# A change to a kernel

A Trainium2 kernel in raw Bass. Each change is traced through the code before it is run; then its result is given, and at the end why.

## The inputs

From the reference program:

~~~python
kernel_name = 'mk_recurrent_d1_jaxref_r4_8a3611'
~~~

The reference program's inputs, by name, type and shape:

~~~text
L0_attn_x: float32 [1, 4096, 256]
L0_attn_time_decay: float32 [256]
L0_attn_time_first: float32 [256]
L0_attn_time_mix_k: float32 [1, 1, 256]
L0_attn_time_mix_v: float32 [1, 1, 256]
L0_attn_time_mix_r: float32 [1, 1, 256]
L0_attn_Wk: float32 [256, 256]
L0_attn_Wv: float32 [256, 256]
L0_attn_Wr: float32 [256, 256]
L0_attn_Wo: float32 [256, 256]
L0_ffn_cn_w1: float32 [256, 256]
L0_ffn_cn_b1: float32 [256]
L0_ffn_cn_w2: float32 [256, 128]
L0_ffn_cn_b2: float32 [128]
L0_ffn_cn_w3: float32 [128, 64]
L0_ffn_cn_b3: float32 [64]
L0_ffn_cn_w4: float32 [64, 1]
L0_ffn_cn_b4: float32 [1]
L0_ffn_gc_w1: float32 [256, 128]
L0_ffn_gc_b1: float32 [128]
L0_ffn_gc_w2: float32 [128, 64]
L0_ffn_gc_b2: float32 [64]
L0_ffn_gc_w3: float32 [64, 1]
L0_ffn_gc_b3: float32 [1]
L0_ffn_adaptive_range: float32 [1]
~~~

## The kernel

This version passes the check below. Parts that the changes do not touch are left out, as marked.

~~~python
from contextlib import ExitStack
import concourse.bass as bass
from concourse import mybir
F32 = mybir.dt.float32
F32R = mybir.dt.float32r
ALU = mybir.AluOpType
ACT = mybir.ActivationFunctionType
AX_X = mybir.AxisListType.X
P = 128
EXP_LN_SET = "natural_log_exp_and_others"
LN_EPS = 1e-5
NEG_INF = -1e38
BASE_COUPLING = 0.1
CYCLES = 3
AHEAD = CYCLES
NET_LAG = (-AHEAD, 0, 1)
MIX_LAG = -1
WKV_LAG = 0
Y_LAG = 1
OUT_LAG = 2
TANH_RING = AHEAD + 1
DECAY, FIRST, MIX, CN_B1, CN_B2, CN_B3, CN_B4, GC_B1, GC_B2, GC_B3, RANGE, SIGN, NVEC = (
    0, 2, 4, 10, 12, 13, 14, 15, 16, 17, 18, 19, 20)
class Slot:
    def __init__(self, tiles, base, reg=None):
        self.tiles, self.base, self.reg = tiles, base, reg
    def live(self, lag):
        return 0 <= self.base - lag < self.tiles
    def count(self, lag, per_tile, k=0):
        const = per_tile * (self.base - lag) + k
        if self.reg is None:
            return max(0, min(const, per_tile * self.tiles))
        assert const > 0
        return self.reg * per_tile + const
    def round(self, chain, per_round, k=0):
        const = per_round * (self.base - max(NET_LAG[chain], 0) + 1) + k
        return const if self.reg is None else self.reg * per_round + const
    def tile(self, lag):
        return self.base - lag if self.reg is None else self.reg + (self.base - lag)
def rwkv_coupled_ffn(nc, x, vec, wk_t, wv_t, wr_t, wo_t, cn_w1, cn_w2, cn_w3, cn_w4, gc_w1, gc_w2, gc_w3, out):
    T, C = x.shape
    M = C // P
    TN = 512
    NT = T // TN
    SUB = TN // P
    D2 = cn_w2.shape[1]
    D3 = cn_w3.shape[1]
    SLOTS = NT + OUT_LAG
    LOOPS = ((OUT_LAG + 1, NT - AHEAD), (NT - AHEAD, NT + MIX_LAG))
# ... lines 50 to 52 left out
    with ExitStack() as ctx:
        def sb(name, *shape):
            return ctx.enter_context(nc.sbuf_tensor(name, [P, *shape], F32))
        def sb_split(name, *shape):
            return [ctx.enter_context(nc.sbuf_tensor(f"{name}_{part}", [P, *shape], F32R))
                    for part in ("high", "low")]
        def sem(name):
            return ctx.enter_context(nc.semaphore(name))
# ... lines 61 to 95 left out
        kv = sb("kv", 2, M, TN)
        r_tanh = sb("r_tanh", M, TN)
        rel = sb("rel", M, TN)
        ex = sb("ex", 4, M, TN)
        STATE_Y, TOKEN_Y, STATE_W, TOKEN_W = range(4)
# ... lines 101 to 115 left out
        o_tanh = sb("o_tanh", SUB, C)
        gate = sb("gate", SUB, C)
        resid = sb("resid", SUB, C)
        w_g1 = y[:, :, 0:D2]
        last_resid = mixed[:, 0, :, :].rearrange("p m t -> p (m t)").rearrange("p (s c) -> p s c", c=C)
        XS = 4
        x_stage = ex[:, :, :, :].rearrange("p a m t -> p a (m t)").rearrange("p a (s c) -> p a s c", c=C)
        xn_stage = kv[:, :, :, :].rearrange("p a m t -> p a (m t)").rearrange("p a (s c) -> p a s c", c=C)
        ps = ctx.enter_context(nc.psum_tensor("ps", [P, 8, TN], F32))
        KVR_BANK = 2 * CYCLES
        GLOBAL_BANK = 2
        def banks_by_token(first):
            return ps[:, first:first + 2, :].rearrange("p b t -> p (b t)").rearrange("p (s c) -> p s c", c=C)
        tok = banks_by_token(KVR_BANK)
# ... lines 130 to 165 left out
        s_relu = sem("output_exponents_done")
# ... lines 167 to 185 left out
        s_g1 = [sem(f"h1_done_{c}") for c in range(CYCLES)]
        s_g2 = [sem(f"h2_done_{c}") for c in range(CYCLES)]
        s_g3 = [sem(f"h3_done_{c}") for c in range(CYCLES)]
        s_th = [sem(f"tanh_done_{c}") for c in range(CYCLES)]
        s_cs = [sem(f"coupling_done_{c}") for c in range(CYCLES)]
        s_mul = [sem(f"turn_done_{c}") for c in range(CYCLES)]
        s_st = [sem(f"state_done_{c}") for c in range(CYCLES)]
        s_tp = sem("out_transposed")
        s_ot = sem("o_tanh_done")
        s_gate = sem("gate_done")
        s_proj = sem("out_projected")
        s_z = sem("gated_done")
        s_xr = sem("residual_loaded")
        s_xl = sem("last_residual_loaded")
        s_add = sem("sum_done")
        s_out = sem("out_stored")
        def last_round(chain, per_round, k):
            assert chain == 1
            return per_round * (NT + 1) + k
        def half_tile(h):
            return slice(h * TN // 2, (h + 1) * TN // 2)
        NET_ORDER = (2, 0, 1)
        def run_slots(eng, slot_body, drain=None):
            for j in range(LOOPS[0][0]):
                slot_body(Slot(NT, j))
            for first, end in LOOPS:
                with eng.Fori(0, end - first) as i:
                    slot_body(Slot(NT, first, i))
            if drain:
                drain(*(Slot(NT, j) for j in range(LOOPS[-1][1], SLOTS)))
            else:
                for j in range(LOOPS[-1][1], SLOTS):
                    slot_body(Slot(NT, j))
        def xt_cols(slot, lag, first=1):
            if slot.reg is None:
                at = (slot.base - lag) * TN + first
                return xt[:, :, at:at + TN]
            return xt[:, :, bass.ds(slot.reg * TN + ((slot.base - lag) * TN + first), TN)]
        def coupling_of(s, lag):
            if s.reg is None:
                return tanh_0[:, s.tile(lag) % TANH_RING, :]
            return tanh_0[:, :, :].rearrange("p r t -> p (r t)")[
                :, bass.ds((s.tile(lag) % TANH_RING) * TN, TN)]
        def is_last(s, lag):
            return s.reg is None and s.tile(lag) == NT - 1
        def wkv_of(s, lag):
            return num if is_last(s, lag) else y
        def reciprocal_of(s):
            return den if is_last(s, Y_LAG) else rec
        def projected_tile(s):
            return banks_by_token(4) if is_last(s, OUT_LAG) else tok
        def turned_tile(s):
            if s.live(NET_LAG[0]):
                return tok
            return banks_by_token(0)
        def prologue_cols(t):
            return xt[:, :, 1 + t * TN:1 + (t + 1) * TN]
        def source(slot, cycle, lag):
            return xt_cols(slot, lag) if cycle == 0 else state[cycle - 1][:, :, :]
        MIX_AFTER = 2
        PROLOGUE_NET = {1: [(0, 0)], 2: [(0, 1)], 3: [(0, 2)], 4: [(1, 0)], 5: [(1, 1)], 6: [(1, 2)],
                        7: [(2, 0), (2, 1), (2, 2)]}
        block = ctx.enter_context(nc.Block())
        @block.sync
        def _(sp):
            def rows(w):
                return w.rearrange("(k p) n -> p k n", p=P)
            def load_x(g):
                if g >= XS:
                    sp.wait_ge(s_xn_v, g - XS + 1)
                    sp.wait_ge(s_xn_s, 2 * (g - XS + 1))
                    sp.wait_ge(s_xn_p, g - XS + 1)
                sp.dma_start(x_stage[:, g % XS, :, :], x_tiles[g]).then_inc(s_x[g % XS], 16)
            def load_w(dst, src, loaded):
                sp.dma_start(dst, src).then_inc(loaded, 16)
            for h in range(2):
                sp.dma_start(x_stage[:, 0, 2 * h:2 * h + 2, :], x_tiles[0, :, 2 * h:2 * h + 2, :]
                             ).then_inc(s_x0[h], 16)
            sp.dma_start(vecs[:, :], vec).then_inc(s_vec, 16)
            load_x(1)
            load_w(w_c1[:, :, :], rows(cn_w1), s_wc)
            load_x(2)
            load_w(w_c2[:, :, :], rows(cn_w2), s_wc)
            load_x(3)
            load_w(w_c3[:, :], cn_w3, s_wc)
            load_w(w_c4[0:D3, :], cn_w4, s_wc)
            load_x(4)
            load_w(w_g1[:, :, :], rows(gc_w1), s_wg)
            load_w(w_g2[:, :], gc_w2, s_wg)
            load_w(w_g3[0:D3, :], gc_w3, s_wg)
            load_x(5)
            for i, w in enumerate((wk_t, wv_t, wr_t)):
                load_w(w_kvr[:, i, :, :], rows(w), s_wt)
            load_x(6)
            load_w(w_o[:, :, :], rows(wo_t), s_wt)
            load_x(7)
            def slot_body(s):
                if s.live(OUT_LAG):
                    sp.wait_ge(s_out, s.count(OUT_LAG, 16))
                    sp.dma_start(resid[:, :, :], x_tiles[s.tile(OUT_LAG)]).then_inc(s_xr, 16)
                    sp.wait_ge(s_add, s.count(OUT_LAG, 1, 1))
                    sp.dma_start(out_tiles[s.tile(OUT_LAG)], resid[:, :, :]).then_inc(s_out, 16)
            def drain(a, b, c):
                slot_body(a)
                sp.wait_ge(s_kvr, 6 * NT)
                sp.dma_start(last_resid, x_tiles[NT - 1]).then_inc(s_xl, 16)
                slot_body(b)
                for h in range(2):
                    sp.wait_ge(s_add, NT + h)
                    sp.dma_start(out_tiles[NT - 1, :, 2 * h:2 * h + 2, :],
                                 last_resid[:, 2 * h:2 * h + 2, :]).then_inc(s_out, 16)
            run_slots(sp, slot_body, drain)
            sp.wait_ge(s_out, 16 * (NT + 1))
        @block.gpsimd
        def _(pool):
            nc.gpsimd.memset(ident[:, :], 0.0).then_inc(s_zero, 1)
            pool.wait_ge(s_zero, 1)
            nc.gpsimd.affine_select(out=ident[:, :], in_=ident[:, :], compare_op=ALU.not_equal, fill=1.0,
                                    base=0, pattern=[[-1, P]], channel_multiplier=1).then_inc(s_ident, 1)
            nc.gpsimd.memset(xt[:, :, 0:1], 0.0).then_inc(s_init, 1)
            nc.gpsimd.memset(opq[:, 0, :, 0:1], NEG_INF).then_inc(s_init, 1)
            nc.gpsimd.memset(opq[:, 1:3, :, 0:1], 0.0).then_inc(s_init, 1)
            pool.wait_ge(s_init, 3)
            nc.gpsimd.memset(power[:, :], -0.5).then_inc(s_power, 1)
            pool.wait_ge(s_power, 1)
            def inverse_std(g):
                pool.wait_ge(s_mv, SUB * (g + 1))
                nc.gpsimd.tensor_scalar(var_eps[:, g, :], meanvar[:, g, :, 1], 1.0, LN_EPS, ALU.mult,
                                        ALU.add).then_inc(s_ve, 1)
                pool.wait_ge(s_ve, g + 1)
                nc.gpsimd.tensor_tensor(rstd[:, g, :], var_eps[:, g, :], power[:, :], ALU.pow).then_inc(s_rstd, 1)
            def difference(s):
                if s.live(MIX_LAG):
                    pool.wait_ge(s_mix, s.count(MIX_LAG, 3 * M))
                    nc.gpsimd.tensor_tensor(diff[:, :, :], xt_cols(s, MIX_LAG), xt_cols(s, MIX_LAG, 0),
                                            ALU.subtract).then_inc(s_diff, 1)
            inverse_std(0)
            for g in range(NT):
                if 1 <= g < NT - 1:
                    inverse_std(g + 1)
                pool.wait_ge(s_shift, g + 1)
                if g >= 2:
                    pool.wait_ge(s_xt, M * (g - 1))
                nc.gpsimd.tensor_scalar(xn_stage[:, g % 2, 1, :], x_stage[:, g % XS, 1, :], rstd[:, g, 1:2],
                                        shift[:, g, 1:2], ALU.mult, ALU.add).then_inc(s_xn_p, 1)
                if g == 0:
                    inverse_std(1)
                if g == MIX_AFTER:
                    pool.wait_ge(s_xe, M)
                    difference(Slot(NT, MIX_LAG))
            pool.wait_ge(s_xe, M * NT)
            def slot_body(s):
                difference(s)
                if s.live(OUT_LAG) and s.live(OUT_LAG - 1):
                    pool.wait_ge(s_xr, s.count(OUT_LAG, 16, 16))
                    pool.wait_ge(s_z, s.count(OUT_LAG, 2, 2))
                    nc.gpsimd.tensor_tensor(resid[:, :, :], gate[:, :, :], resid[:, :, :],
                                            ALU.add).then_inc(s_add, 1)
            run_slots(pool, slot_body)
        @block.scalar
        def _(act):
# ... lines 347 to 349 left out
            def gelu1(c, round_start, chunks=range(M)):
                for m in chunks:
                    act.wait_ge(s_h1[c], round_start(c, M, m + 1))
                    nc.scalar.activation(h1[c][:, m, :], ps[:, 2 * c + m, :], ACT.Gelu,
                                         bias=vecs[:, CN_B1 + m:CN_B1 + m + 1]).then_inc(s_g1[c], 1)
            def gelu2(c, round_start):
                act.wait_ge(s_h2[c], round_start(c, 1, 1))
                nc.scalar.activation(h2[c][:, :], ps[:, 2 * c, :], ACT.Gelu,
                                     bias=vecs[:, CN_B2:CN_B2 + 1]).then_inc(s_g2[c], 1)
            def gelu3(c, round_start):
                act.wait_ge(s_h3[c], round_start(c, 1, 1))
                nc.scalar.activation(h3[c][0:D3, :], ps[0:D3, 2 * c + 1, :], ACT.Gelu,
                                     bias=vecs[0:D3, CN_B3:CN_B3 + 1]).then_inc(s_g3[c], 1)
            def tanh_logit(c, round_start, dst):
                act.wait_ge(s_lg[c], round_start(c, 1, 1))
                nc.scalar.activation(dst, ps[:, 2 * c, :], ACT.Tanh, scale=0.5,
                                     bias=half_b4[:, :]).then_inc(s_th[c], 1)
            def prologue_round(c, per_round, k):
                return k
            def normalise(g):
                act.wait_ge(s_shift, g + 1)
                if g >= 2:
                    act.wait_ge(s_xt, M * (g - 1))
                for k in range(SUB // 2, SUB):
                    nc.scalar.activation(xn_stage[:, g % 2, k, :], x_stage[:, g % XS, k, :], ACT.Identity,
                                         bias=shift[:, g, k:k + 1], scale=rstd[:, g, k:k + 1]
                                         ).then_inc(s_xn_s, 1)
            def store_xt(g):
                for m in range(M):
                    act.wait_ge(s_xt, M * g + m + 1)
                    nc.scalar.activation(xt[:, m, 1 + g * TN:1 + (g + 1) * TN], ps[:, KVR_BANK + m, :],
                                         ACT.Identity, accum_out=tile_sums[:, m, g:g + 1]).then_inc(s_xe, 1)
# ... lines 382 to 389 left out
            def store_k(s, m):
                act.wait_ge(s_kvr, s.count(WKV_LAG, 6, m + 1))
                act.wait_ge(s_rel, s.count(WKV_LAG, 1))
                nc.scalar.copy(kv[:, 0, m, :], ps[:, KVR_BANK + m, :]).then_inc(s_kv, 1)
            act.wait_ge(s_gp, 1)
            nc.scalar.activation(g_h1[:, :], ps[:, GLOBAL_BANK, 0:1], ACT.Gelu,
# ... lines 396 to 408 left out
            for c in range(1, CYCLES):
                act.wait_ge(s_th[c], 1)
            def coupling(s, c):
                lag = max(NET_LAG[c], 0)
                if s.live(lag):
                    if c == 0:
                        act.wait_ge(s_th[0], max(1, s.base - AHEAD + 2) + (0 if s.reg is None else s.reg))
                        factor = coupling_of(s, 0)
                    else:
                        act.wait_ge(s_th[c], s.round(c, 1, 1))
                        factor = coup[c][:, :]
                    nc.scalar.activation(factor, factor, ACT.Identity, scale=beta[:, :],
                                         bias=alpha[:, :]).then_inc(s_cs[c], 1)
            def store_v(s, m):
                if s.live(WKV_LAG):
                    act.wait_ge(s_kvr, s.count(WKV_LAG, 6, M + m + 1))
                    act.wait_ge(s_bv, s.count(WKV_LAG, 1))
                    nc.scalar.copy(kv[:, 1, m, :], ps[:, KVR_BANK + m, :]).then_inc(s_kv, 1)
            def log_den(s):
                if s.live(Y_LAG):
                    act.wait_ge(s_den, s.count(Y_LAG, 1, 1))
                    if not is_last(s, Y_LAG):
                        act.wait_ge(s_y, s.count(Y_LAG, 1))
                    nc.scalar.activation(reciprocal_of(s)[:, :, :], den[:, :, :], ACT.Ln).then_inc(s_ln, 1)
            def reciprocal(s):
                if s.live(Y_LAG):
                    act.wait_ge(s_ln, s.count(Y_LAG, 1, 1))
                    nc.scalar.activation(reciprocal_of(s)[:, :, :], reciprocal_of(s)[:, :, :], ACT.Exp,
                                         scale=-1.0).then_inc(s_rec, 1)
            def output_exponents(s):
                if s.live(WKV_LAG):
                    act.wait_ge(s_rel, s.count(WKV_LAG, 1, 1))
                    for m in range(M):
                        nc.scalar.activation(ex[:, STATE_Y, m, :], rel[:, m, :], ACT.Relu, scale=-1.0,
                                             bias=vecs[:, FIRST + m:FIRST + m + 1]).then_inc(s_relu, 1)
                        nc.scalar.activation(ex[:, TOKEN_Y, m, :], rel[:, m, :], ACT.Relu,
                                             bias=neg_first[:, m:m + 1]).then_inc(s_relu, 1)
            def store_r(s):
                if s.live(WKV_LAG):
                    for m in range(M):
                        act.wait_ge(s_kvr, s.count(WKV_LAG, 6, 2 * M + m + 1))
                        act.wait_ge(s_numr, s.count(WKV_LAG, 1))
                        nc.scalar.copy(r_tanh[:, m, :], ps[:, KVR_BANK + m, :]).then_inc(s_r, 1)
            def exponentials(s):
                if s.live(WKV_LAG):
                    for i, (kind, scale) in enumerate(((STATE_W, 1.0), (TOKEN_W, -1.0))):
                        act.wait_ge(s_arg, s.count(WKV_LAG, 2 * M, M * (i + 1)))
                        nc.scalar.activation(ex[:, kind, :, :], ex[:, kind, :, :], ACT.Exp,
                                             scale=scale).then_inc(s_ex, 1)
                    act.wait_ge(s_relu, s.count(WKV_LAG, 2 * M, 2 * M))
                    nc.scalar.activation(ex[:, 0:2, :, :], ex[:, 0:2, :, :], ACT.Exp, scale=-1.0).then_inc(s_ex, 1)
            def tanh_r(s):
                if s.live(WKV_LAG):
                    act.wait_ge(s_r, s.count(WKV_LAG, M, M))
                    nc.scalar.activation(r_tanh[:, :, :], r_tanh[:, :, :], ACT.Tanh, scale=0.5).then_inc(s_rt, 1)
            def tanh_out(s):
                if s.live(OUT_LAG):
                    for h in range(2):
                        act.wait_ge(s_tp, s.count(OUT_LAG, 2, h + 1))
                        act.wait_ge(s_gate, s.count(OUT_LAG, 2))
                        nc.scalar.activation(o_tanh[:, 2 * h:2 * h + 2, :], turned_tile(s)[:, 2 * h:2 * h + 2, :],
                                             ACT.Tanh, scale=0.5).then_inc(s_ot, 1)
            def exp_session(s):
                if s.live(WKV_LAG) or s.live(Y_LAG):
                    nc.scalar.preload_act_table_set(EXP_LN_SET)
                    store_v(s, 0)
                    log_den(s)
                    store_v(s, 1)
                    reciprocal(s)
                    output_exponents(s)
                    store_r(s)
                    exponentials(s)
                    nc.scalar.preload_act_table(ACT.Gelu)
            def slot_body(s):
                nets = [c for c in NET_ORDER if s.live(NET_LAG[c])]
                if s.base > 0:
                    for m in range(M):
                        store_k(s, m)
                coupling(s, 0)
                exp_session(s)
                for c in (2, 0):
                    if c in nets:
                        gelu1(c, s.round)
                tanh_out(s)
                if 1 in nets:
                    gelu1(1, s.round)
                tanh_r(s)
                for layer in (gelu2, gelu3):
                    for c in nets:
                        layer(c, s.round)
                for c in nets:
                    if c == 0:
                        act.wait_ge(s_mul[0], s.count(0, 1))
                    elif s.live(c):
                        act.wait_ge(s_mul[c], s.count(c, 1, 1))
                    tanh_logit(c, s.round, coup[c][:, :] if c else coupling_of(s, NET_LAG[0]))
                for c in (2, 1):
                    coupling(s, c)
            def drain(a, b, c):
# ... lines 508 to 514 left out
                tanh_out(a)
                gelu3(1, a.round)
                gelu2(2, a.round)
                act.wait_ge(s_mul[1], NT - 1)
                tanh_logit(1, a.round, coup[1][:, :])
                coupling(a, 1)
                gelu3(2, a.round)
                exp_session(b)
                gelu1(1, last_round, (0,))
                tanh_r(a)
                act.wait_ge(s_mul[2], NT - 2)
                tanh_logit(2, a.round, coup[2][:, :])
                gelu1(1, last_round, (1,))
                coupling(a, 2)
                gelu2(1, last_round)
                tanh_out(b)
                gelu3(1, last_round)
                act.wait_ge(s_mul[1], NT)
                tanh_logit(1, last_round, coup[1][:, :])
                for h in range(2):
                    act.wait_ge(s_th[1], last_round(1, 1, 1))
                    act.wait_ge(s_mul[2], NT - 1)
                    nc.scalar.activation(coup[2][:, half_tile(h)], coup[1][:, half_tile(h)], ACT.Identity,
                                         scale=beta[:, :], bias=alpha[:, :]).then_inc(s_cs[2], 1)
                tanh_out(c)
            run_slots(act, slot_body, drain)
        @block.vector
        def _(dve):
            V = nc.vector
            dve.wait_ge(s_vec, 16)
            V.tensor_scalar(neg_first[:, :], vecs[:, FIRST:FIRST + M], -1.0, None, ALU.mult).then_inc(s_const, 1)
            V.tensor_scalar(half_b4[:, :], vecs[:, CN_B4:CN_B4 + 1], 0.5, None, ALU.mult).then_inc(s_const, 1)
            V.tensor_scalar(half_g3[:, :], vecs[:, GC_B3:GC_B3 + 1], 0.5, None, ALU.mult).then_inc(s_const, 1)
            V.tensor_tensor(range_sign[:, :], vecs[:, RANGE:RANGE + 1], vecs[:, SIGN:SIGN + 1],
                            ALU.mult).then_inc(s_const, 1)
            V.tensor_scalar(base_sign[:, :], vecs[:, SIGN:SIGN + 1], BASE_COUPLING, None,
                            ALU.mult).then_inc(s_const, 1)
            dve.wait_ge(s_const, 4)
            V.tensor_scalar(beta[:, :], range_sign[:, :], 0.3, None, ALU.mult).then_inc(s_const, 1)
            dve.wait_ge(s_decay, 1)
            V.tensor_scalar(decay[:, :], decay_pos[:, :], -1.0, None, ALU.mult).then_inc(s_const, 1)
            def tile_stats(g):
                if g:
# ... lines 558 to 565 left out
            def tile_shift(g):
                dve.wait_ge(s_rstd, g + 1)
                V.scalar_tensor_tensor(out=shift[:, g, :], in0=meanvar[:, g, :, 0], scalar=-1.0,
                                       in1=rstd[:, g, :], op0=ALU.mult, op1=ALU.mult).then_inc(s_shift, 1)
            def mix(s, projections=range(3)):
                if s.live(MIX_LAG):
                    prev = xt_cols(s, MIX_LAG, 0)
                    dve.wait_ge(s_diff, s.count(MIX_LAG, 1, 1))
                    for w in projections:
                        dve.wait_ge(s_kvr, max(0, s.count(MIX_LAG, 6, 2 * w - 4)) if s.reg is None else
                                    s.count(MIX_LAG, 6, 2 * w - 4))
                        for m in range(M):
# ... lines 578 to 581 left out
            def split(parts, whole, waits=()):
                V.tensor_copy(parts[0], whole).then_inc(s_split, 1)
                for wait in waits:
                    dve.wait_ge(*wait)
                V.tensor_tensor(parts[1], whole, parts[0].bitcast(F32), ALU.subtract).then_inc(s_split, 1)
            def split_xt(s):
                if s.live(NET_LAG[0]):
                    dve.wait_ge(s_h1[0], s.round(0, M))
                    split([part[:, :, :] for part in xt_split], xt_cols(s, NET_LAG[0]),
                          [(s_split, s.round(0, 2, 1))])
# ... lines 592 to 594 left out
            for g in range(NT):
# ... lines 596 to 601 left out
                V.tensor_scalar(xn_stage[:, g % 2, 0, :], x_stage[:, g % XS, 0, :], meanvar[:, g, 0, 0:1],
                                rstd[:, g, 0:1], ALU.subtract, ALU.mult).then_inc(s_xn_v, 1)
                if g == MIX_AFTER + 4:
                    dve.wait_ge(s_wc, 16 * 4)
# ... lines 606 to 608 left out
            dve.wait_ge(s_wt, 16 * 4)
            V.tensor_scalar(w_o[:, :, :], w_o[:, :, :], 0.25, None, ALU.mult).then_inc(s_const, 1)
            dve.wait_ge(s_xe, M * NT)
            V.tensor_reduce(ctx_sum[:, :], tile_sums[:, :, :], AX_X, ALU.add).then_inc(s_sum, 1)
            dve.wait_ge(s_sum, 1)
            V.tensor_scalar(ctx_mean[:, :], ctx_sum[:, :], 1.0 / T, None, ALU.mult).then_inc(s_mean, 1)
            dve.wait_ge(s_ga, 3)
            V.tensor_tensor(alpha[:, :], range_sign[:, :], g_tanh[:, :], ALU.mult).then_inc(s_alpha, 1)
            dve.wait_ge(s_alpha, 1)
            V.scalar_tensor_tensor(out=alpha[:, :], in0=alpha[:, :], scalar=0.7, in1=base_sign[:, :],
                                   op0=ALU.mult, op1=ALU.add).then_inc(s_alpha, 1)
            def update(s, c):
                lag = c
                if s.live(lag):
                    src = source(s, c, lag)
                    dst = h1[0] if c == 1 and s.reg is None and s.tile(lag) == NT - 1 else state[c]
                    dve.wait_ge(s_cs[c], s.count(lag, 1, 1))
                    if c:
                        dve.wait_ge(s_st[c - 1], s.count(lag, M, M))
                    if c == 0 and s.live(OUT_LAG):
                        dve.wait_ge(s_st[2], s.count(OUT_LAG, M, M))
                    tu = turned[c % 2]
                    factor = coup[c][:, :] if c else coupling_of(s, 0)
                    V.tensor_tensor(tu[:, :, :], factor.unsqueeze(1).to_broadcast([P, M, TN]), src,
                                    ALU.mult).then_inc(s_mul[c], 1)
                    dve.wait_ge(s_mul[c], s.count(lag, 1, 1))
                    if dst is h1[0]:
                        dve.wait_ge(s_h2[0], NT - AHEAD + 1)
                    elif c + 1 < CYCLES:
                        dve.wait_ge(s_h1[c + 1], s.count(lag, M, M))
                        if s.live(lag + 1):
                            dve.wait_ge(s_st[c + 1], s.count(lag + 1, M, M))
                    else:
                        dve.wait_ge(s_tp, s.count(lag, 2))
                    V.tensor_tensor(dst[:, 0, :], src[:, 0, :], tu[:, 1, :], ALU.add).then_inc(s_st[c], 1)
                    V.tensor_tensor(dst[:, 1, :], src[:, 1, :], tu[:, 0, :], ALU.subtract).then_inc(s_st[c], 1)
            O, PN, Q = 0, 1, 2
            def maxima(s):
                if s.live(WKV_LAG):
                    for m in range(M):
                        dve.wait_ge(s_kv, s.count(WKV_LAG, 2 * M, m + 1))
                        dve.wait_ge(s_carry, s.count(WKV_LAG, 1))
                        V.tensor_tensor_scan(opq[:, O, m, 1:1 + TN], decay[:, m:m + 1].to_broadcast([P, TN]),
                                             kv[:, 0, m, :], opq[:, O, m, 0:1], ALU.add, ALU.max).then_inc(s_o, 1)
            def exponents(s):
                if s.live(WKV_LAG):
                    dve.wait_ge(s_o, s.count(WKV_LAG, M, M))
                    dve.wait_ge(s_relu, s.count(WKV_LAG, 2 * M))
                    V.tensor_tensor(rel[:, :, :], opq[:, O, :, 0:TN], kv[:, 0, :, :],
                                    ALU.subtract).then_inc(s_rel, 1)
                    dve.wait_ge(s_rel, s.count(WKV_LAG, 1, 1))
                    for kind, op in ((STATE_W, ALU.min), (TOKEN_W, ALU.max)):
                        for m in range(M):
                            V.tensor_scalar(ex[:, kind, m, :], rel[:, m, :], decay[:, m:m + 1], 0.0, ALU.add,
                                            op).then_inc(s_arg, 1)
            def recurrences(s):
                if s.live(WKV_LAG):
                    dve.wait_ge(s_ex, s.count(WKV_LAG, 3, 2))
                    dve.wait_ge(s_st[0], s.count(0, M, M))
                    dve.wait_ge(s_kv, s.count(WKV_LAG, 2 * M, 2 * M))
                    V.tensor_tensor(b2v[:, :, :], ex[:, TOKEN_W, :, :], kv[:, 1, :, :], ALU.mult).then_inc(s_b2v, 1)
                    for m in range(M):
                        V.tensor_tensor_scan(opq[:, Q, m, 1:1 + TN], ex[:, STATE_W, m, :], ex[:, TOKEN_W, m, :],
                                             opq[:, Q, m, 0:1], ALU.mult, ALU.add).then_inc(s_q, 1)
                    dve.wait_ge(s_b2v, s.count(WKV_LAG, 1, 1))
                    for m in range(M):
                        V.tensor_tensor_scan(opq[:, PN, m, 1:1 + TN], ex[:, STATE_W, m, :], b2v[:, m, :],
                                             opq[:, PN, m, 0:1], ALU.mult, ALU.add).then_inc(s_p, 1)
            def gate_state(s, halves=range(2)):
                if s.live(OUT_LAG):
                    dve.wait_ge(s_add, s.count(OUT_LAG, 1))
                    for h in halves:
                        dve.wait_ge(s_ot, s.count(OUT_LAG, 2, h + 1))
                        V.scalar_tensor_tensor(out=gate[:, 2 * h:2 * h + 2, :], in0=o_tanh[:, 2 * h:2 * h + 2, :],
                                               scalar=1.0, in1=turned_tile(s)[:, 2 * h:2 * h + 2, :], op0=ALU.add,
                                               op1=ALU.mult).then_inc(s_gate, 1)
            def denominator(s):
                if s.live(WKV_LAG):
                    dve.wait_ge(s_ex, s.count(WKV_LAG, 3, 3))
                    dve.wait_ge(s_q, s.count(WKV_LAG, M, M))
                    dve.wait_ge(s_ln, s.count(WKV_LAG, 1))
                    V.tensor_tensor(den[:, :, :], ex[:, STATE_Y, :, :], opq[:, Q, :, 0:TN],
                                    ALU.mult).then_inc(s_aq, 1)
                    dve.wait_ge(s_p, s.count(WKV_LAG, M, M))
                    dve.wait_ge(s_numr, s.count(WKV_LAG, 1))
                    V.tensor_tensor(num[:, :, :], ex[:, STATE_Y, :, :], opq[:, PN, :, 0:TN],
                                    ALU.mult).then_inc(s_ap, 1)
                    dve.wait_ge(s_aq, s.count(WKV_LAG, 1, 1))
                    V.tensor_tensor(den[:, :, :], ex[:, TOKEN_Y, :, :], den[:, :, :], ALU.add).then_inc(s_den, 1)
            def numerator(s):
                if s.live(WKV_LAG):
                    V.tensor_tensor(b2v[:, :, :], ex[:, TOKEN_Y, :, :], kv[:, 1, :, :], ALU.mult).then_inc(s_bv, 1)
                    dve.wait_ge(s_ap, s.count(WKV_LAG, 1, 1))
                    V.tensor_copy(opq[:, :, :, 0:1], opq[:, :, :, TN:TN + 1]).then_inc(s_carry, 1)
                    dve.wait_ge(s_bv, s.count(WKV_LAG, 1, 1))
                    V.tensor_tensor(num[:, :, :], num[:, :, :], b2v[:, :, :], ALU.add).then_inc(s_num, 1)
            def wkv_output(s):
                if s.live(Y_LAG):
                    dve.wait_ge(s_rec, s.count(Y_LAG, 1, 1))
                    dve.wait_ge(s_numr, s.count(Y_LAG, 1, 1))
                    if not is_last(s, Y_LAG):
                        dve.wait_ge(s_proj, s.count(Y_LAG, 2))
                    V.tensor_tensor(wkv_of(s, Y_LAG)[:, :, :], num_r[:, :, :],
                                    reciprocal_of(s)[:, :, :], ALU.mult).then_inc(s_y, 1)
            def times_r(s):
                if s.live(WKV_LAG):
                    dve.wait_ge(s_num, s.count(WKV_LAG, 1, 1))
                    dve.wait_ge(s_rt, s.count(WKV_LAG, 1, 1))
                    if s.live(Y_LAG):
                        dve.wait_ge(s_y, s.count(Y_LAG, 1, 1))
                    V.scalar_tensor_tensor(out=num_r[:, :, :], in0=r_tanh[:, :, :], scalar=1.0, in1=num[:, :, :],
                                           op0=ALU.add, op1=ALU.mult).then_inc(s_numr, 1)
            def gated(s, h):
                if s.live(OUT_LAG):
                    dve.wait_ge(s_gate, s.count(OUT_LAG, 2, h + 1))
                    dve.wait_ge(s_proj, s.count(OUT_LAG, 2, h + 1))
                    V.tensor_tensor(gate[:, 2 * h:2 * h + 2, :], projected_tile(s)[:, 2 * h:2 * h + 2, :],
                                    gate[:, 2 * h:2 * h + 2, :], ALU.mult).then_inc(s_z, 1)
            def slot_body(s):
                update(s, 2)
                update(s, 1)
                maxima(s)
                exponents(s)
                split_xt(s)
                update(s, 0)
                mix(s)
                recurrences(s)
                gate_state(s)
                denominator(s)
                if s.live(NET_LAG[0]):
                    numerator(s)
                    wkv_output(s)
                    for h in range(2):
                        gated(s, h)
                else:
                    for h in range(2):
                        gated(s, h)
                    wkv_output(s)
                    numerator(s)
                times_r(s)
            def drain(a, b, c):
# ... lines 750 to 752 left out
                exponents(a)
                update(a, 0)
                recurrences(a)
                denominator(a)
                gate_state(a)
                update(b, 1)
                wkv_output(a)
                for h in range(2):
                    gated(a, h)
                numerator(a)
                times_r(a)
                update(b, 2)
                wkv_output(b)
                gate_state(b)
                for h in range(2):
                    gated(b, h)
                for h in range(2):
                    half = half_tile(h)
                    dve.wait_ge(s_cs[2], NT + h)
                    dve.wait_ge(s_st[1], M * NT)
                    V.tensor_tensor(turned[0][:, :, half], coup[2][:, half].unsqueeze(1).to_broadcast(
                        [P, M, TN // 2]), h1[0][:, :, half], ALU.mult).then_inc(s_mul[2], 1)
                    dve.wait_ge(s_mul[2], NT + h)
                    dve.wait_ge(s_tp, 2 * (NT - 1))
                    V.tensor_tensor(state[2][:, 0, half], h1[0][:, 0, half], turned[0][:, 1, half],
                                    ALU.add).then_inc(s_st[2], 1)
                    V.tensor_tensor(state[2][:, 1, half], h1[0][:, 1, half], turned[0][:, 0, half],
                                    ALU.subtract).then_inc(s_st[2], 1)
                dve.wait_ge(s_xl, 16)
                gate_state(c, (0,))
                gated(c, 0)
                gate_state(c, (1,))
                gated(c, 1)
                for h in range(2):
                    dve.wait_ge(s_z, 2 * (NT - 1) + h + 1)
                    V.tensor_tensor(last_resid[:, 2 * h:2 * h + 2, :], gate[:, 2 * h:2 * h + 2, :],
                                    last_resid[:, 2 * h:2 * h + 2, :], ALU.add).then_inc(s_add, 1)
            run_slots(dve, slot_body, drain)
        @block.tensor
        def _(pe):
            mm = nc.tensor.matmul
            pe.wait_ge(s_ident, 1)
            def layer1(c, round_start, src, ready=None):
                if ready:
                    pe.wait_ge(*ready)
                pe.wait_ge(s_th[c], round_start(c, 1, 0))
                for m in range(M):
                    for k in range(M):
                        last = mm(ps[:, 2 * c + m, :], w_c1[:, k, m * P:(m + 1) * P], src[:, k, :],
                                  start=(k == 0), stop=(k == M - 1))
                    last.then_inc(s_h1[c], 1)
            def layer1_split(c, round_start, splits):
                pe.wait_ge(s_split, splits)
                pe.wait_ge(s_th[c], round_start(c, 1, 0))
                products = [(k, w, x) for w, x in ((1, 0), (0, 1), (0, 0)) for k in range(M)]
                for m in range(M):
                    for i, (k, w, x) in enumerate(products):
                        last = mm(ps[:, 2 * c + m, :], w_c1_split[w][:, k, m * P:(m + 1) * P],
                                  xt_split[x][:, k, :], start=(i == 0), stop=(i == len(products) - 1))
                    last.then_inc(s_h1[c], 1)
            def layer2(c, round_start):
                pe.wait_ge(s_g1[c], round_start(c, M, M))
                for k in range(M):
                    last = mm(ps[:, 2 * c, :], w_c2[:, k, :], h1[c][:, k, :], start=(k == 0), stop=(k == M - 1))
                last.then_inc(s_h2[c], 1)
            def layer3(c, round_start):
                pe.wait_ge(s_g2[c], round_start(c, 1, 1))
                mm(ps[0:D3, 2 * c + 1, :], w_c3[:, :], h2[c][:, :], start=True, stop=True).then_inc(s_h3[c], 1)
            def logits(c, round_start):
                pe.wait_ge(s_g3[c], round_start(c, 1, 1))
                mm(ps[:, 2 * c, :], w_c4[0:D3, :], h3[c][0:D3, :], start=True, stop=True).then_inc(s_lg[c], 1)
            def prologue_round(c, per_round, k):
                return k
            def prologue_net(step):
                for layer, t in PROLOGUE_NET.get(step, ()):
                    if layer == 0:
                        layer1(t, prologue_round, prologue_cols(t), (s_xe, M * (t + 1)))
                    else:
                        (layer2, layer3)[layer - 1](t, prologue_round)
# ... lines 832 to 845 left out
            def project(s, w, m):
                pe.wait_ge(s_mix, s.count(WKV_LAG, 3 * M, M * (w + 1)))
                if w == 0:
                    pe.wait_ge(s_z, s.count(OUT_LAG, 2))
                else:
                    pe.wait_ge(s_kv, s.count(WKV_LAG, 2 * M, M * (w - 1) + m + 1))
                for k in range(M):
                    last = mm(ps[:, KVR_BANK + m, :], w_kvr[:, w, k, m * P:(m + 1) * P],
                              mixed[:, w, k, :], start=(k == 0), stop=(k == M - 1))
                last.then_inc(s_kvr, 1)
            pe.wait_ge(s_wg, 16 * 3)
            pe.wait_ge(s_wt, 16 * 4)
            pe.wait_ge(s_xe, M * NT)
            logits(0, prologue_round)
            pe.wait_ge(s_mean, 1)
            for m in range(M):
                last = mm(ps[:, GLOBAL_BANK, 0:1], w_g1[:, m, :], ctx_mean[:, m:m + 1], start=(m == 0),
                          stop=(m == 1))
            last.then_inc(s_gp, 1)
            logits(2, prologue_round)
            pe.wait_ge(s_ga, 1)
            mm(ps[0:D3, GLOBAL_BANK, 1:2], w_g2[:, :], g_h1[:, :], start=True, stop=True).then_inc(s_gp, 1)
            project(Slot(NT, 0), 0, 0)
            pe.wait_ge(s_ga, 2)
            mm(ps[:, GLOBAL_BANK, 2:3], w_g3[0:D3, :], g_h2[0:D3, :], start=True, stop=True).then_inc(s_gp, 1)
            project(Slot(NT, 0), 0, 1)
            pe.wait_ge(s_ga, 3)
            logits(1, prologue_round)
            pe.wait_ge(s_const, 8)
            def turn_state(s):
                if s.live(OUT_LAG):
                    last_tile = s.reg is None and s.tile(OUT_LAG) == NT - 1
                    pe.wait_ge(s_st[2], s.count(OUT_LAG, M, M))
                    if not s.live(NET_LAG[0]):
                        pe.wait_ge(s_th[0], NT - AHEAD + 1)
                    for h in range(2):
                        if s.live(NET_LAG[0]):
                            pe.wait_ge(s_r, s.count(WKV_LAG, M, h + 1))
                            pe.wait_ge(s_z, s.count(OUT_LAG, 2))
                        if last_tile and h:
                            pe.wait_ge(s_st[2], M * (NT + 1))
                        pe.wait_ge(s_gate, s.count(OUT_LAG, 2))
                        for k in (2 * h, 2 * h + 1):
                            for m in range(M):
                                last = nc.tensor.transpose(turned_tile(s)[:, k, m * P:(m + 1) * P],
                                                           state[2][:, m, k * P:(k + 1) * P], ident[:, :])
                        last.then_inc(s_tp, 1)
            def project_out(s, h, parts=range(2)):
                if s.live(OUT_LAG):
                    src, dst = wkv_of(s, OUT_LAG), projected_tile(s)
                    pe.wait_ge(s_y, s.count(OUT_LAG, 1, 1))
                    if is_last(s, OUT_LAG):
                        pe.wait_ge(s_th[2], NT)
                    elif s.live(NET_LAG[0]):
                        pe.wait_ge(s_gate, s.count(OUT_LAG, 2, h + 1))
                    else:
                        pe.wait_ge(s_r, s.count(WKV_LAG, M, h + 1))
                        pe.wait_ge(s_z, s.count(OUT_LAG, 2))
                    for k in [2 * h + part for part in parts]:
                        for m in range(M):
                            last = mm(dst[:, k, :], src[:, m, k * P:(k + 1) * P], w_o[:, m, :],
                                      start=(m == 0), stop=(m == M - 1))
                    if 1 in parts:
                        last.then_inc(s_proj, 1)
            def slot_body(s):
                nets = [c for c in NET_ORDER if s.live(NET_LAG[c])]
                if s.live(WKV_LAG):
                    for w in range(3):
                        for m in range(M):
                            if s.base > 0 or w > 0:
                                project(s, w, m)
                if 2 in nets:
                    layer1(2, s.round, state[1], (s_st[1], s.count(1, M, M)))
                if 0 in nets:
                    layer1_split(0, s.round, s.round(0, 2, 2))
                turn_state(s)
                if 1 in nets:
                    layer1(1, s.round, state[0], (s_st[0], s.count(0, M, M)))
                if not s.live(NET_LAG[0]):
                    project_out(s, 0)
                    project_out(s, 1)
                for c in nets:
                    layer2(c, s.round)
                if s.live(NET_LAG[0]):
                    project_out(s, 0)
                    project_out(s, 1)
                for layer in (layer3, logits):
                    for c in nets:
                        layer(c, s.round)
            def drain(a, b, c):
# ... lines 936 to 938 left out
                layer1(2, a.round, state[1], (s_st[1], a.count(1, M, M)))
                turn_state(a)
                layer1(1, a.round, state[0], (s_st[0], a.count(0, M, M)))
                project_out(a, 0)
                layer2(1, a.round)
                project_out(a, 1, (0,))
                layer3(1, a.round)
                layer2(2, a.round)
                logits(1, a.round)
                project_out(a, 1, (1,))
                layer3(2, a.round)
                logits(2, a.round)
                layer1(1, last_round, h1[0], (s_st[1], M * NT))
                project_out(b, 0)
                layer2(1, last_round)
                project_out(b, 1)
                turn_state(b)
                layer3(1, last_round)
                project_out(c, 0)
                logits(1, last_round)
                project_out(c, 1)
                turn_state(c)
            run_slots(pe, slot_body, drain)
def kernel(**inputs):
    import numpy as np
    import concourse.bacc as bacc
    from concourse import mybir as _mybir
    from concourse.bass_utils import run_bass_kernel_spmd as run
    a = {k: np.asarray(v) for k, v in inputs.items()}
    x = a["L0_attn_x"]
    T, C = x.shape[1:]
    def chunks(v):
        return np.ascontiguousarray(v.reshape(-1, P).T)
    vec = np.zeros((P, NVEC), np.float32)
    vec[:, DECAY:DECAY + 2] = chunks(a["L0_attn_time_decay"])
    vec[:, FIRST:FIRST + 2] = chunks(a["L0_attn_time_first"])
    for i, n in enumerate("kvr"):
        vec[:, MIX + 2 * i:MIX + 2 * i + 2] = chunks(a[f"L0_attn_time_mix_{n}"])
    vec[:, CN_B1:CN_B1 + 2] = chunks(a["L0_ffn_cn_b1"])
    vec[:, CN_B2] = a["L0_ffn_cn_b2"]
    vec[0:64, CN_B3] = a["L0_ffn_cn_b3"]
    vec[:, CN_B4] = a["L0_ffn_cn_b4"]
    vec[:, GC_B1] = a["L0_ffn_gc_b1"]
    vec[0:64, GC_B2] = a["L0_ffn_gc_b2"]
    vec[:, GC_B3] = a["L0_ffn_gc_b3"]
    vec[:, RANGE] = a["L0_ffn_adaptive_range"]
    vec[0:64, SIGN] = 1.0
    vec[64:P, SIGN] = -1.0
    arrays = {
        "x": x.reshape(T, C), "vec": vec,
        "wk_t": a["L0_attn_Wk"].T, "wv_t": a["L0_attn_Wv"].T, "wr_t": a["L0_attn_Wr"].T, "wo_t": a["L0_attn_Wo"].T,
        "cn_w1": a["L0_ffn_cn_w1"], "cn_w2": a["L0_ffn_cn_w2"], "cn_w3": a["L0_ffn_cn_w3"],
        "cn_w4": np.repeat(a["L0_ffn_cn_w4"], P, axis=1),
        "gc_w1": a["L0_ffn_gc_w1"], "gc_w2": a["L0_ffn_gc_w2"],
        "gc_w3": np.repeat(a["L0_ffn_gc_w3"], P, axis=1),
    }
    arrays = {k: np.ascontiguousarray(v) for k, v in arrays.items()}
    nc = bacc.Bacc("TRN2", target_bir_lowering=False, num_devices=1)
    args = [nc.dram_tensor(k, v.shape, _mybir.dt.from_np(v.dtype), kind="ExternalInput").ap()
            for k, v in arrays.items()]
    out = nc.dram_tensor("out", (T, C), F32, kind="ExternalOutput").ap()
    rwkv_coupled_ffn(nc, *args, out)
    r = run(nc, [arrays], core_ids=[0])
    return r.results[0]["out"].reshape(1, T, C)
~~~

## The check

Each version is built for the chip and then run in the instruction-level simulator with its race detector on. The run must end, and the outputs must be finite and agree with the reference within bounds. A version can fail by a data race, a semaphore race, a deadlock, NaN or inf, wrong values, a read of memory that it has not written, or a refusal by the build. The simulator fills memory that was never written with NaN and refuses most reads of bytes that still belong to an earlier tile.

## Change 1, to the kernel above

~~~diff
--- before.py
+++ after.py
@@ -198,6 +198,7 @@
         s_xr = sem("residual_loaded")
         s_xl = sem("last_residual_loaded")
         s_add = sem("sum_done")
+        s_last = sem("last_sum_done")
         s_out = sem("out_stored")
         def last_round(chain, per_round, k):
             assert chain == 1
@@ -232,9 +233,19 @@
             return num if is_last(s, lag) else y
         def reciprocal_of(s):
             return den if is_last(s, Y_LAG) else rec
+        def tokens_of(buffer, last_buffer, s):
+            if is_last(s, OUT_LAG):
+                return last_buffer.rearrange("p m t -> p (m t)").rearrange("p (s c) -> p s c", c=C)
+            return buffer
+        def o_tanh_of(s):
+            return tokens_of(o_tanh, kv[:, 0, :, :], s)
+        def gate_of(s):
+            return tokens_of(gate, rel[:, :, :], s)
         def projected_tile(s):
             return banks_by_token(4) if is_last(s, OUT_LAG) else tok
         def turned_tile(s):
+            if is_last(s, OUT_LAG):
+                return banks_by_token(2)
             if s.live(NET_LAG[0]):
                 return tok
             return banks_by_token(0)
@@ -291,7 +302,7 @@
                 sp.dma_start(last_resid, x_tiles[NT - 1]).then_inc(s_xl, 16)
                 slot_body(b)
                 for h in range(2):
-                    sp.wait_ge(s_add, NT + h)
+                    sp.wait_ge(s_last, h + 1)
                     sp.dma_start(out_tiles[NT - 1, :, 2 * h:2 * h + 2, :],
                                  last_resid[:, 2 * h:2 * h + 2, :]).then_inc(s_out, 16)
             run_slots(sp, slot_body, drain)
@@ -465,8 +476,9 @@
                 if s.live(OUT_LAG):
                     for h in range(2):
                         act.wait_ge(s_tp, s.count(OUT_LAG, 2, h + 1))
-                        act.wait_ge(s_gate, s.count(OUT_LAG, 2))
-                        nc.scalar.activation(o_tanh[:, 2 * h:2 * h + 2, :], turned_tile(s)[:, 2 * h:2 * h + 2, :],
+                        if not is_last(s, OUT_LAG):
+                            act.wait_ge(s_gate, s.count(OUT_LAG, 2))
+                        nc.scalar.activation(o_tanh_of(s)[:, 2 * h:2 * h + 2, :], turned_tile(s)[:, 2 * h:2 * h + 2, :],
                                              ACT.Tanh, scale=0.5).then_inc(s_ot, 1)
             def exp_session(s):
                 if s.live(WKV_LAG) or s.live(Y_LAG):
@@ -527,8 +539,8 @@
                 gelu1(1, last_round, (1,))
                 coupling(a, 2)
                 gelu2(1, last_round)
+                gelu3(1, last_round)
                 tanh_out(b)
-                gelu3(1, last_round)
                 act.wait_ge(s_mul[1], NT)
                 tanh_logit(1, last_round, coup[1][:, :])
                 for h in range(2):
@@ -676,10 +688,13 @@
                                              opq[:, PN, m, 0:1], ALU.mult, ALU.add).then_inc(s_p, 1)
             def gate_state(s, halves=range(2)):
                 if s.live(OUT_LAG):
-                    dve.wait_ge(s_add, s.count(OUT_LAG, 1))
+                    if is_last(s, OUT_LAG):
+                        dve.wait_ge(s_relu, 2 * M * NT)
+                    else:
+                        dve.wait_ge(s_add, s.count(OUT_LAG, 1))
                     for h in halves:
                         dve.wait_ge(s_ot, s.count(OUT_LAG, 2, h + 1))
-                        V.scalar_tensor_tensor(out=gate[:, 2 * h:2 * h + 2, :], in0=o_tanh[:, 2 * h:2 * h + 2, :],
+                        V.scalar_tensor_tensor(out=gate_of(s)[:, 2 * h:2 * h + 2, :], in0=o_tanh_of(s)[:, 2 * h:2 * h + 2, :],
                                                scalar=1.0, in1=turned_tile(s)[:, 2 * h:2 * h + 2, :], op0=ALU.add,
                                                op1=ALU.mult).then_inc(s_gate, 1)
             def denominator(s):
@@ -722,8 +737,8 @@
                 if s.live(OUT_LAG):
                     dve.wait_ge(s_gate, s.count(OUT_LAG, 2, h + 1))
                     dve.wait_ge(s_proj, s.count(OUT_LAG, 2, h + 1))
-                    V.tensor_tensor(gate[:, 2 * h:2 * h + 2, :], projected_tile(s)[:, 2 * h:2 * h + 2, :],
-                                    gate[:, 2 * h:2 * h + 2, :], ALU.mult).then_inc(s_z, 1)
+                    V.tensor_tensor(gate_of(s)[:, 2 * h:2 * h + 2, :], projected_tile(s)[:, 2 * h:2 * h + 2, :],
+                                    gate_of(s)[:, 2 * h:2 * h + 2, :], ALU.mult).then_inc(s_z, 1)
             def slot_body(s):
                 update(s, 2)
                 update(s, 1)
@@ -765,8 +780,6 @@
                 wkv_output(b)
                 gate_state(b)
                 for h in range(2):
-                    gated(b, h)
-                for h in range(2):
                     half = half_tile(h)
                     dve.wait_ge(s_cs[2], NT + h)
                     dve.wait_ge(s_st[1], M * NT)
@@ -778,6 +791,8 @@
                                     ALU.add).then_inc(s_st[2], 1)
                     V.tensor_tensor(state[2][:, 1, half], h1[0][:, 1, half], turned[0][:, 0, half],
                                     ALU.subtract).then_inc(s_st[2], 1)
+                for h in range(2):
+                    gated(b, h)
                 dve.wait_ge(s_xl, 16)
                 gate_state(c, (0,))
                 gated(c, 0)
@@ -785,8 +800,8 @@
                 gated(c, 1)
                 for h in range(2):
                     dve.wait_ge(s_z, 2 * (NT - 1) + h + 1)
-                    V.tensor_tensor(last_resid[:, 2 * h:2 * h + 2, :], gate[:, 2 * h:2 * h + 2, :],
-                                    last_resid[:, 2 * h:2 * h + 2, :], ALU.add).then_inc(s_add, 1)
+                    V.tensor_tensor(last_resid[:, 2 * h:2 * h + 2, :], gate_of(c)[:, 2 * h:2 * h + 2, :],
+                                    last_resid[:, 2 * h:2 * h + 2, :], ALU.add).then_inc(s_last, 1)
             run_slots(dve, slot_body, drain)
         @block.tensor
         def _(pe):
@@ -872,19 +887,21 @@
             pe.wait_ge(s_ga, 3)
             logits(1, prologue_round)
             pe.wait_ge(s_const, 8)
-            def turn_state(s):
+            def turn_state(s, halves=range(2)):
                 if s.live(OUT_LAG):
-                    last_tile = s.reg is None and s.tile(OUT_LAG) == NT - 1
                     pe.wait_ge(s_st[2], s.count(OUT_LAG, M, M))
-                    if not s.live(NET_LAG[0]):
+                    if is_last(s, OUT_LAG):
+                        pe.wait_ge(s_th[1], last_round(1, 1, 1))
+                    elif not s.live(NET_LAG[0]):
                         pe.wait_ge(s_th[0], NT - AHEAD + 1)
-                    for h in range(2):
+                    for h in halves:
                         if s.live(NET_LAG[0]):
                             pe.wait_ge(s_r, s.count(WKV_LAG, M, h + 1))
                             pe.wait_ge(s_z, s.count(OUT_LAG, 2))
-                        if last_tile and h:
+                        if not is_last(s, OUT_LAG):
+                            pe.wait_ge(s_gate, s.count(OUT_LAG, 2))
+                        elif h:
                             pe.wait_ge(s_st[2], M * (NT + 1))
-                        pe.wait_ge(s_gate, s.count(OUT_LAG, 2))
                         for k in (2 * h, 2 * h + 1):
                             for m in range(M):
                                 last = nc.tensor.transpose(turned_tile(s)[:, k, m * P:(m + 1) * P],
@@ -951,13 +968,15 @@
                 layer1(1, last_round, h1[0], (s_st[1], M * NT))
                 project_out(b, 0)
                 layer2(1, last_round)
-                project_out(b, 1)
+                project_out(b, 1, (0,))
+                layer3(1, last_round)
                 turn_state(b)
-                layer3(1, last_round)
+                logits(1, last_round)
+                project_out(b, 1, (1,))
                 project_out(c, 0)
-                logits(1, last_round)
+                turn_state(c, (0,))
                 project_out(c, 1)
-                turn_state(c)
+                turn_state(c, (1,))
             run_slots(pe, slot_body, drain)
 def kernel(**inputs):
     import numpy as np
~~~

### Trace

1. Hunks in order.
   - `s_last`: one new semaphore.
   - `tokens_of`, `o_tanh_of`, `gate_of`: for the last tile, o_tanh is `kv[:, 0]` and gate is `rel`, both viewed as [P, 4, C].
   - `turned_tile`: the last tile moves from banks 0-1 to banks 2-3.
   - Sync: the two final stores wait on `s_last`, not `s_add`.
   - `tanh_out`: no `s_gate` wait for the last tile, new destination.
   - Scalar drain: `gelu3(1, last_round)` goes before `tanh_out(b)`.
   - `gate_state`: `s_relu >= 2*M*NT` replaces the `s_add` wait on the last tile.
   - `gated`: uses `gate_of`.
   - Vector drain: `gated(b, h)` moves behind the half-tile turn loop. The final sums increment `s_last`.
   - `turn_state`: takes halves, and the last tile waits on `s_th[1]` instead of `s_th[0]` and `s_gate`.
   - Tensor drain: `project_out(b, 1)` is split around layer3, `turn_state(b)` and logits. `turn_state(c)` is split by half.

2. Numbers. The highest load is `load_x(7)`, giving NT = 8. M = 2, SUB = 4, and C = 256 from M = C // P. The drain slots are a = 7, b = 8, c = 9, with output tiles 5, 6, 7. `is_last(s, OUT_LAG)` holds for c alone; register slots short-circuit on `s.reg is None`. Slots before c therefore keep their buffers and banks, and in `turn_state` they keep the same waits.

3. Are the new views legal? `kv[:, 0, :, :]` and `rel[:, :, :]` are each [P, 2, 512], contiguous, 1024 elements, which equals 4 * 256. The rearrange has the form already used for `last_resid`. Both are F32 SBUF. Scalar writes `kv[:, 0]`; Vector reads it and writes `rel`. Each Vector operation takes one PSUM input: `turned_tile` in `gate_state`, `projected_tile` in `gated`. Shapes agree.

4. Can Scalar overwrite `kv[:, 0]` while Vector still reads it? The readers for tile 7 are `maxima(a)` and the subtraction in `exponents(a)`. The latter waits `s_o` for 16, then increments `s_rel` to 8. Scalar passed `act.wait_ge(s_rel, s.count(WKV_LAG, 1, 1))` = 8 in `output_exponents`, within `exp_session`, long before `tanh_out(c)`. Later recurrences and the numerator read `kv[:, 1]`. The earlier write by `store_k` is ordered through `s_kv` and `s_rel`. That line closes the first replaced buffer.

5. Can Vector overwrite `rel` too early? Scalar's Relu reads give 2*M per tile, 32 in total, and the wait is `2 * M * NT` = 32. Vector's own reads in `exponents` increment `s_arg`. Scalar waits for `s_arg` before the exponentials, and Vector waits for `s_ex` in `recurrences`. Those reads are finished as well.

6. Does dropping `s_add` on tile 7 expose GPSIMD's read of `gate` for tile 6? GPSIMD reads the buffer `gate` after `s_z >= 14`. The last tile writes only `rel`, so the bytes are disjoint. `gate_state(b)` still waits `s_add >= 6`. The omitted `s_gate` wait in `tanh_out(c)` protected `o_tanh`, which c no longer writes.

7. Banks 2-3 belong to chain 1. Chain 1 in slot 7 is round 9, and `last_round(1, 1, 1)` = 9 + 1 = 10. At `s_th[1] >= 10` the last tanh has read bank 2. Its logits waited on gelu3, which read bank 3, and that followed gelu2 and gelu1. Tensor may write both banks. Half 0 (k = 0, 1) lies in bank 2 and half 1 in bank 3. While Scalar and Vector read bank 2, Tensor writes banks 5 and 3. Vector reads bank 2 only after `s_ot >= 15`, so it does not overlap Scalar there. The Trainium skill's PSUM page calls same bank and quadrant access by two engines a collision even on disjoint columns; the split by bank avoids it.

8. Banks 0-1 for b: `turn_state(b)` waits `s_gate >= 12`, which covers the readers of a. Nothing writes them afterwards. Banks 4-5 for c: `s_th[2] >= 8` is chain 2's final round, b's predecessor in slot a (8 - 1 + 1 = 8). Gated(c, 0) reads bank 4 while half 1 writes bank 5.

9. The split of `project_out(b, 1)`: part 0 writes k = 2 in bank 7 without an increment; part 1 writes k = 3, then raises `s_proj` to 14. Does anyone read bank 7 in between? `gated(b, 1)` waits for 14, and `gated(b, 0)` reads bank 6 at 13. The second start flag clears written-bits after k = 2 has finished accumulating; data stay, as the PSUM page states. The interposed layer3 and transposes use banks 3 and 0-1.

10. Half-tile data for c: `s_st[2]` is 14 after tile 6, then 16 and 18. Half 0 waits 16 and reads token blocks 0 and 1, matching the first 256 columns. Half 1 waits 18. Overwriting `state[2]` follows `s_tp >= 14`, from `turn_state(b)`. `s_mul[2]` goes 7, 8, 9 and the waits are 8 and 9. `s_cs[2]` likewise.

11. Does the reordered drain close a cycle?
   - Tensor layer3 needs gelu2, which Scalar has issued earlier.
   - Scalar gelu3 follows layer3. `turn_state(b)` needs `s_st[2] >= 14` from `update(b, 2)`, whose input `s_cs[2] >= 7` is `coupling(a, 2)`, earlier on Scalar.
   - `tanh_out(b)` then runs, which releases `gate_state(b)` on Vector.
   - Logits need only gelu3. Tanh raises `s_th[1]` to 10 given `s_mul[1] >= 8` from `update(b, 1)`.
   - The halves of `coup[2]` need `s_mul[2] >= 7`, already given, then 8 for nothing on Scalar. Vector proceeds to 16 and 18.
   - `project_out(c, 0)` needs `s_y >= 8`, from `wkv_output(b)` before `gate_state(b)`.
   - `gated(b)` needs `s_proj` 13 and 14, neither dependent on the halves.
   - `turn_state(c, (0,))` at 16 lets Scalar produce 15; `gated(c, 0)` needs `s_proj` 15, issued before.
   The chain has no loop.

12. Final sums: `s_z` is 14 after b, and the waits are 15 and 16. `s_last` counts 1 and 2 from Vector alone, matching `h + 1`. `s_add` now comes from GPSIMD alone and reaches 7, needed by Sync in slot b. `s_out` ends at 7 * 16 + 32 = 144 = 16 * 9. Each half store reads columns whose sum has completed.

13. Moved `gated(b)`: it keeps `s_gate` 13, 14 and `s_proj` waits, and the loop in front touches `coup[2]`, `turned[0]`, `h1[0]`, `state[2]`, none shared. `h1[0]` is complete at `s_st[1] >= 16`.

14. Omitted drain lines precede every changed drain instruction and cannot be judged; the printed waits suffice. One semaphore more is a small addition, though the printed list is partial.

15. Forecast: no fault found. The riskiest new access is the transpose of tile 7 into banks 2-3, closed by `pe.wait_ge(s_th[1], last_round(1, 1, 1))`; next is the write to `rel`, closed by `dve.wait_ge(s_relu, 2 * M * NT)`. The version is expected to pass.

Verdict before the run: it passes the check (chance of passing: 91 in 100).

### Result

The version passed the check.

## Why change 1 passed

A near version failed with a semaphore race:

~~~text
SemaphoreRace: SP (I-144) waits for semaphore $196 sum_done >= 7, which can be met by Pool (I-311) (incremented it to 7) and also by DVE (I-1922) (incremented it to 8): on hardware the wait may pass after either.
~~~

From that version to this one:

~~~diff
--- before.py
+++ after.py
@@ -199,4 +199,5 @@
         s_xl = sem("last_residual_loaded")
         s_add = sem("sum_done")
+        s_last = sem("last_sum_done")
         s_out = sem("out_stored")
         def last_round(chain, per_round, k):
@@ -302,5 +303,5 @@
                 slot_body(b)
                 for h in range(2):
-                    sp.wait_ge(s_add, NT + h)
+                    sp.wait_ge(s_last, h + 1)
                     sp.dma_start(out_tiles[NT - 1, :, 2 * h:2 * h + 2, :],
                                  last_resid[:, 2 * h:2 * h + 2, :]).then_inc(s_out, 16)
@@ -801,5 +802,5 @@
                     dve.wait_ge(s_z, 2 * (NT - 1) + h + 1)
                     V.tensor_tensor(last_resid[:, 2 * h:2 * h + 2, :], gate_of(c)[:, 2 * h:2 * h + 2, :],
-                                    last_resid[:, 2 * h:2 * h + 2, :], ALU.add).then_inc(s_add, 1)
+                                    last_resid[:, 2 * h:2 * h + 2, :], ALU.add).then_inc(s_last, 1)
             run_slots(dve, slot_body, drain)
         @block.tensor
~~~

The easiest place to break was `sum_done`. SP stores tile 6 in `slot_body(b)` after `sp.wait_ge(s_add, s.count(OUT_LAG, 1, 1))`, a wait for 7. Pool gives the seventh increment when it has added `resid`.

In the kernel before the change, DVE also incremented `s_add` for the last tile. `gate_state(c)` first ran `dve.wait_ge(s_add, s.count(OUT_LAG, 1))`, also 7, so DVE's increments always came after Pool's seventh.

The change swaps that wait for `dve.wait_ge(s_relu, 2 * M * NT)`, which is 32 and orders DVE against Scalar's reads of `rel`, not against Pool. The near version kept `.then_inc(s_add, 1)` on the last sums. Its message names the result: SP's wait for 7 can be met by Pool (I-311) or DVE (I-1922). DVE's half-sum could stand in for Pool's missing one, and SP could store `resid` too early (not run on a chip).

Here the last sums use `.then_inc(s_last, 1)` and SP waits `sp.wait_ge(s_last, h + 1)`. `s_add` then has one incrementing engine, Pool, which reaches 7, and `s_last` has one, DVE, which reaches 2. The rule, that a wait must not be met by an increment that it did not count, comes from the message.

The trace in hindsight. Step 12 decided it: "`s_add` now comes from GPSIMD alone and reaches 7". Step 6 considered the dropped `s_add` wait only for the bytes of `gate`; no step said that the same wait had ordered DVE's increments behind Pool's, and step 15 named other accesses as riskiest. Step 8 is false in "slot a (8 - 1 + 1 = 8)": slot a has base 7, and `a.round(2, 1, 1)` is (7 - 1 + 1) + 1 = 8. The wait value stands. Step 4 rests on `exp_session` for slot a, which lies in left-out drain lines, as step 14 admits in general. The pass settles, for the simulator only, the doubt over those lines and the bank moves.

To carry over. When a buffer move drops a wait on a semaphore that two engines increment, check whether that wait also ordered their increments. If it did, check for each remaining wait that every increment it does not count is still ordered after the wait or after the increments that it counts.
